# A change to a kernel

A Trainium2 kernel in raw Bass. Each change is traced through the code before it is run; then its result is given, and at the end why.

## The inputs

From the reference program:

~~~python
kernel_name = 'mk_seq_postln_d1_jaxref_r4_8f460c'
~~~

The reference program's inputs, by name, type and shape:

~~~text
L0_attn_x: float32 [1, 4096, 256]
L0_attn_Wd_q_w: float32 [256, 128]
L0_attn_Wd_q_b: float32 [128]
L0_attn_Wu_q_w: float32 [128, 256]
L0_attn_Wu_q_b: float32 [256]
L0_attn_Wq_r_w: float32 [128, 256]
L0_attn_Wq_r_b: float32 [256]
L0_attn_Wk_r_w: float32 [256, 256]
L0_attn_Wk_r_b: float32 [256]
L0_attn_Wd_kv_w: float32 [256, 128]
L0_attn_Wd_kv_b: float32 [128]
L0_attn_Wu_k_w: float32 [128, 256]
L0_attn_Wu_k_b: float32 [256]
L0_attn_Wu_v_w: float32 [128, 256]
L0_attn_Wu_v_b: float32 [256]
L0_attn_Wo_w: float32 [256, 256]
L0_attn_Wo_b: float32 [256]
L0_ffn_weight_int8: int8 [256, 256]
L0_ffn_weight_scale: float32 [256, 1]
L0_ffn_bias: float32 [256]
~~~

## The kernel

This version passes the check below. Parts that the changes do not touch are left out, as marked.

~~~python
import numpy as np
import concourse.bass as bass
from concourse import mybir
from contextlib import ExitStack
S = 4096
D = 256
DQ = 128
H = 16
HD = D // H
EPS = 1e-5
SCALE = 1.0 / float(np.sqrt(np.float32(H + DQ + DQ)))
CH = 512
NCH = S // CH
HALF = S // 2
TH = HALF // 128
NT = 2 * H
PAIRS = NT // 2
KT = S // 128
QB = HALF // CH
BATCHES1 = ((TH, 22), (22, 28), (28, KT))
BATCHES2 = ((0, 12), (12, 22), (22, KT))
UPPER = KT // 2
BY_VECTOR = (15, 30, 31)
FIRST_BY_VECTOR = (15,)
SLOTS, SLOT = 3, 2
BANKS = (6, 7)
RING = 24
def by_vector(t):
    return BY_VECTOR if t else FIRST_BY_VECTOR
def head_blocks(t):
    low, high = ([kt for kt in half if kt not in by_vector(t)] for half in (range(UPPER), range(UPPER, KT)))
    both = min(len(low), len(high))
    blocks = [b for n in range(both) for j in range(QB) for b in ((low[n], j), (high[n], j))]
    return blocks + [(kt, j) for kt in low[both:] + high[both:] for j in range(QB)]
HEAD_BLOCKS = [head_blocks(t) for t in range(NT)]
GROUPS = [(t, blocks[n:n + SLOT]) for t, blocks in enumerate(HEAD_BLOCKS) for n in range(0, len(blocks), SLOT)]
STEPS_ALL = len(GROUPS)
HEAD_STEP = [next(g for g, (of, _) in enumerate(GROUPS) if of == t) for t in range(NT)] + [STEPS_ALL]
TILES = [(t, kt) for t in range(NT) for kt in by_vector(t)]
CYCLES = len(TILES)
PLACE = {(t, kt, j): (g * SLOT + k) % RING for g, (t, blocks) in enumerate(GROUPS) for k, (kt, j) in enumerate(blocks)}
LAG = 4
VALUE_PHASES = (0, 1)
BLOCK_PHASES = (2, 1)
FIRST_BLOCKS = 14
BEFORE = 3
BEHIND = 4
VECTOR_LATE = 4
URGENT = 4
def value_steps(t):
    length = HEAD_STEP[t + 1] - HEAD_STEP[t]
    steps = []
    for k in range(KT):
        s = HEAD_STEP[t] + LAG + k * length // KT
        s = max(s, steps[-1] + 1 if steps else 0)
        while s % SLOTS not in VALUE_PHASES:
            s += 1
        steps.append(min(s, STEPS_ALL))
    return steps
VALUE_STEPS = [value_steps(t) for t in range(NT)]
TURN = [steps[0] for steps in VALUE_STEPS] + [STEPS_ALL]
def make_block_steps():
    steps = []
    for t in range(NT):
        first = TURN[t] + BEHIND if t else 0
        last = TURN[t + 1] - BEFORE if t + 1 < NT else STEPS_ALL - 20
        n = FIRST_BLOCKS if t == 0 else len(BY_VECTOR) * QB
        n = min(n, QB * CYCLES - len(steps))
        for k in range(n):
            s = first + (last - first) * k // (n - 1)
            s += s % SLOTS not in BLOCK_PHASES and k < n - 1
            steps.append(s)
    return steps
BLOCK_STEP = make_block_steps()
assert BLOCK_STEP == sorted(BLOCK_STEP) and len(BLOCK_STEP) == QB * CYCLES
COPY_AFTER = {FIRST_BLOCKS - 1 + len(BY_VECTOR) * QB * t: t for t in range(NT - 1)}
COPY_BLOCK = {t: n for n, t in COPY_AFTER.items()}
def value_bank(t):
    return BANKS[(t + 1) % 2]
def block_bank(n):
    return BANKS[sum(n > of for of in COPY_AFTER) % 2]
def make_values():
    at = [[] for _ in range(STEPS_ALL + 1)]
    for t in range(NT):
        places = {kt: [HEAD_STEP[t] + n // SLOT for n, (of, j) in enumerate(HEAD_BLOCKS[t]) if of == kt] for kt in range(KT)}
        scalar = sorted((at_steps[-1], at_steps[0], kt) for kt, at_steps in places.items() if at_steps)
        vector = []
        for kt in by_vector(t):
            last = QB * TILES.index((t, kt)) + 2 * QB - 1
            vector.append((BLOCK_STEP[last] + VECTOR_LATE if last < len(BLOCK_STEP) else STEPS_ALL, kt))
        for s in VALUE_STEPS[t]:
            urgent = scalar and scalar[0][1] + RING // SLOT - 1 < s + URGENT
            if vector and not urgent and (vector[0][0] <= s or not scalar):
                at[max(s, min(vector[0][0], STEPS_ALL))].append((t, vector.pop(0)[1]))
            else:
                s = max(s, min(scalar[0][0], STEPS_ALL))
                at[s].append((t, scalar.pop(0)[2]))
    return at
VALUES = make_values()
VALUE_ORDER = [v for at in VALUES for v in at]
assert [t for t, _ in VALUE_ORDER] == [t for t in range(NT) for _ in range(KT)]
VALUE_COUNT = {v: n + 1 for n, v in enumerate(VALUE_ORDER)}
def ring_need(g):
    before = g - RING // SLOT
    return max(VALUE_COUNT[GROUPS[before][0], kt] for kt, _ in GROUPS[before][1]) if before >= 0 else 0
HK = 3 * HD
PROJECT_CYCLE = next(c for c in range(CYCLES) if BLOCK_STEP[QB * c + QB - 1] >= HEAD_STEP[TH + 1])
PROJECT_STEP = {min(BLOCK_STEP[QB * (PROJECT_CYCLE + n) + QB - 1] + 3, BLOCK_STEP[QB * (PROJECT_CYCLE + n + 1)] - 1): n for n in range(TH)}
STATS_BLOCK = QB * (PROJECT_CYCLE + TH)
NORM_BLOCK = STATS_BLOCK + TH + 12
def project_bank(n):
    return block_bank(QB * (PROJECT_CYCLE + n) + QB - 1)
OT = value_bank(0)
assert len(PROJECT_STEP) == TH and NORM_BLOCK + TH + 8 < QB * CYCLES
KR = 6 * HD
KM = KR + 3
K_SCALE = 2.0 ** 6
Q_SCALE = float(np.float32(SCALE / np.log(2.0) * 2.0 ** 8))
UNIT = 2.0 ** 14
EXP_SCALE = float(np.float32(np.log(2.0) / UNIT))
SHIFT_K = -(2.0 ** 7)
LOWEST = -126.0 * UNIT
TO_BITS = 2.0 ** 23 / UNIT
LEAD = 0.013534166053898067
POLY = [float(np.float32(c / LEAD)) for c in
        (0.50996422, 0.31201605, 0.16661336, -0.0021252)]
V_SCALE = float(np.float32(LEAD / 2))
THETA = (np.float32(10000.0) ** (np.float32(-2.0) * np.arange(D // 2, dtype=np.float32))
         / np.float32(D // 2)).astype(np.float32)
TURNED = 32
assert not THETA[TURNED // 2:].any()
FRACTION = 0.55
SUM_LOW = 2.0 ** -88
SUM_HIGH = 2.0 ** 90
SHIFT_MOST = 126.0 / (1.0 - FRACTION) * FRACTION * UNIT / -SHIFT_K
SQUARE_MOST = 6.0e4 ** 2
MAGIC = 1.5 * 2.0 ** 23
W_DQ, W_DKV, W_KR, W_UK, W_QR, W_UQ, W_UV, W_O, W_END = np.cumsum(
    [0, 2 * DQ, 2 * DQ, 2 * D, D, D, D, D, 2 * D]).tolist()
B_DQ, B_DKV, B_KR, B_UK, B_QR, B_UQ, B_UV, B_END = 0, 1, 2, 4, 6, 8, 10, 12
def build(nc, xT_d, x_d, w_d, bias_d, rows_d, tab_d, sel_d, ident_d, w8_d, out_d,
          sum_low=SUM_LOW):
    fp32 = mybir.dt.float32
    fp16 = mybir.dt.float16
    bf16 = mybir.dt.bfloat16
    int32 = mybir.dt.int32
    ALU = mybir.AluOpType
    ACT = mybir.ActivationFunctionType
    AX = mybir.AxisListType.X
    ds = bass.ds
    ctx = ExitStack()
    with ctx:
        def sb(name, shape, dt):
            return ctx.enter_context(nc.sbuf_tensor(name, shape, dt))
        def sem(name):
            return ctx.enter_context(nc.semaphore(name))
        def dram(name, shape, dt):
            return nc.dram_tensor(name, shape, dt).ap()
        q_dram = dram("q_halves", [2, 2, D, HALF], fp16)
        k_dram = dram("k_halves", [2, D, S], fp16)
        q32_dram = dram("q_whole", [2, D, HALF], fp32)
        k32_dram = dram("k_whole", [D, S], fp32)
        m_dram = dram("row_shift", [2, H, HALF], fp16)
        v_dram = dram("head_values", [H, 128, KT * HD], fp32)
        o_dram = dram("head_out", [2, D, HALF], fp32)
        q_rows = q_dram.rearrange("a s (h r) c -> a (s h) r c", r=HD)
        k_rows = k_dram.rearrange("a (h r) c -> a h r c", r=HD)
        m_rows = m_dram.rearrange("s h c -> (s h) c")
        o_rows = o_dram.rearrange("s (h r) c -> (s h) r c", r=HD)
        q3_dram = dram("q_thirds", [3, 2, D, HALF], bf16)
        k3_dram = dram("k_thirds", [3, D, S], bf16)
        m3_dram = dram("row_shift_thirds", [3, 2, H, HALF], bf16)
        q3_rows = q3_dram.rearrange("a s (h r) c -> a (s h) r c", r=HD)
        k3_rows = k3_dram.rearrange("a (h r) c -> a h r c", r=HD)
        m3_rows = m3_dram.rearrange("a s h c -> a (s h) c")
        w = sb("w", [128, W_END], fp32)
        bias = sb("bias", [128, B_END], fp32)
        bias1 = sb("bias1", [128, 2], fp32)
        rows = sb("rows", [128, 4, D], fp32)
        bo, fb = (rows[:, n, :] for n in range(2))
        fs2 = rows[:, 2:4, :]
        sel32 = sb("sel32", [128, 2, H], fp32)
        sel = sb("sel", [128, 2, H], bf16)
        ident = sb("ident", [128, 128], fp32)
        identb = sb("identb", [128, 128], bf16)
        zero_row = sb("zero_row", [1, CH], bf16)
        ones = sb("ones", [128, 128], fp32)
        bv_wide = sb("bv_wide", [128, 2, 128], fp32)
        w8 = sb("w8", [128, 2, D], int32)
        wscaled = w[:, 0:2 * D].rearrange("p (c n) -> p c n", c=2)
        wparts = [w[:, (2 + n) * D:(3 + n) * D].bitcast(bf16).rearrange("p (c n) -> p c n", c=2) for n in range(3)]
        assert 5 * D <= W_UV
        ctkv = sb("ctkv", [128, S], fp32)
        Kst = [sb(f"Kst{p}", [128, HALF], fp16) for p in range(2)]
        Qst = [sb(f"Qst{p}", [128, HALF], fp16) for p in range(2)]
        Vh = [sb(f"Vh{p}", [128, KT, 2 * HD], fp32) for p in range(2)]
        pool_a = sb("parts_or_sums", [128, 4 * 3 * CH], fp32)
        parts = {n: [pool_a[:, (2 * m + p) * 2 * CH:(2 * m + p + 1) * 2 * CH].bitcast(fp16)
                     .rearrange("p (a k c) -> p a k c", a=2, k=2) for p in range(2)] for m, n in enumerate("kq")}
        shift = pool_a[0:H, 8 * CH:8 * CH + HALF].bitcast(fp16)
        o_raw, turned, row_inv = (pool_a[:, n * CH:(n + 1) * CH] for n in range(3))
        o_norm = [pool_a[:, (3 + p) * CH:(4 + p) * CH] for p in range(2)]
        few = CH // 32
        sum_inv = sb("sum_inv", [128, few], fp32)
        sums_ok = sb("sums_ok", [128, few], fp32)
        range_ok = sb("range_ok", [H, 4], fp32)
        small = sb("small", [128, 10], fp32)
        absmax = sb("absmax", [128, 6], fp32)
        xs = sb("xs", [128, 2], fp32)
        flag = sb("flag", [1, 1], int32)
        kmax = sb("kmax", [H, 6], fp32)
        gmax = sb("gmax", [128, H], fp32)
        grest = sb("grest", [H, 128], fp32)
        gpart = sb("gpart", [H, 3, 128], bf16)
        bn = sb("bn", [128, 32, 6], fp32)
        mv = sb("mv", [128, 32, 2], fp32)
        rstd = sb("rstd", [128, 32], fp32)
        nmr = sb("nmr", [128, 32], fp32)
        minus_half = sb("minus_half", [128, TH], fp32)
        arena = sb("arena", [128, 30 * 1024], fp32)
        def cut(at, shape, dt=fp32):
            n = int(np.prod(shape)) // (2 if dt in (bf16, fp16) else 1)
            a = arena[:, at:at + n]
            if dt != fp32:
                a = a.bitcast(dt)
            if len(shape) == 2:
                a = a.rearrange("p (a b) -> p a b", b=shape[1])
            return a
        K1 = 1024
        C = {n: [cut((2 * m + p) * K1, (2, CH)) for p in range(2)] for m, n in enumerate("kq")}
        A = {n: [cut(4 * K1 + (2 * m + p) * CH, (CH,)) for p in range(2)] for m, n in enumerate("kq")}
        B = {n: [cut(6 * K1 + (2 * m + p) * CH, (CH,))[0:TURNED, :] for p in range(2)] for m, n in enumerate("kq")}
# ... lines 233 to 237 left out
        V = arena[:, 22 * K1:30 * K1].rearrange("p (h t r) -> p h t r", h=H, r=HD)
        RING_A, RING_B = 24, 5
        def ring(at, n=1):
            if at < RING_A:
                return arena[:, at * CH:(at + n) * CH]
            return pool_a[:, (RING_B + at - RING_A) * CH:(RING_B + at - RING_A + n) * CH]
        assert RING_A % SLOT == 0 and RING_B + RING - RING_A <= 12
        bits = arena[:, 12 * K1:14 * K1]
        mantissa = arena[:, 14 * K1:16 * K1]
        power = arena[:, 16 * K1:18 * K1]
        poly = [arena[:, (18 + 2 * p) * K1:(20 + 2 * p) * K1] for p in range(2)]
        Y = cut(22 * K1, (KT, D))
# ... lines 250 to 252 left out
        Z = [ctkv[:, :].rearrange("p (t n) -> p t n", n=D), cut(4 * K1, (TH, D))]
# ... lines 254 to 259 left out
        def heads_out(half, k, at, n, rows=slice(0, 128)):
            if half == 0:
                return ctkv[rows, k * HALF + at:k * HALF + at + n]
            return (pool_a[:, 5 * CH:5 * CH + HALF], bits)[k][rows, at:at + n]
        PS = ctx.enter_context(nc.psum_tensor("PS", [128, 8 * CH], fp32))
        def bank(b, n=1):
            return PS[:, b * CH:(b + n) * CH]
        s_w = sem("first_weights_in")
        s_w2 = sem("other_weights_in")
# ... lines 269 to 287 left out
        s_bo = sem("value_bias_projected")
        s_bo2 = sem("out_bias_made")
        s_wp = sem("ffn_weight_part_step")
        s_range = sem("range_step")
# ... lines 292 to 326 left out
        class Attention:
            def __init__(self, tag):
                self.stack = [sem(f"{tag}stack_in{p}") for p in range(2)]
                self.vh = [sem(f"{tag}head_values_in{p}") for p in range(2)]
                self.qk = sem(f"{tag}scores")
                self.exp = sem(f"{tag}exps")
                self.pv = sem(f"{tag}value_products")
                self.norm = sem(f"{tag}normalised_step")
# ... lines 335 to 343 left out
                self.sd = sem(f"{tag}deviations")
                self.rs = sem(f"{tag}inverse_deviations")
                self.z = sem(f"{tag}tiles_normed")
                self.zb = sem(f"{tag}normed_plus_bias")
                self.am = sem(f"{tag}quarter_abs_max")
        fast, full = Attention("a_"), Attention("f_")
        b_qk = sem("block_scores")
        b_bits = sem("block_bits")
        b_split = sem("bits_split")
        b_poly = sem("polynomial_step")
        b_exp = sem("vector_exps")
        p_proj = sem("first_tiles_projected")
        p_added = sem("first_residuals_added")
        p_rs = sem("first_inverse_deviations")
        PV0, QK0, NORM0 = 2 * KT, 2, 14
        NSTEP = 7
        EV0, ST0, RP0 = 8, 16, 12
        GRP = 8
        STEPS = 8
        ROPE = 6
        E0 = EV0 + GRP * NCH
        VALUE_BANKS = [4, 5, 6, 7, 4, 5, 6, 7, 0, 1, 2, 3, 4, 5, 6, 7]
        def load_stack(sp, s, t, par):
            h = t % H
            for half in range(2):
                low = 64 * half
                for at, first, n in ((0, 0, 2), (2, 0, 1)):
                    sp.dma_start(Kst[par][low + HD * at:low + HD * (at + n), :],
                                 k_rows[first:first + n, ds(h, 1), :, half * HALF:(half + 1) * HALF]
                                 .rearrange("a h r c -> (a h) r c")).then_inc(s, 16)
                for at, first, n in ((0, 0, 1), (1, 0, 2)):
                    sp.dma_start(Qst[par][low + HD * at:low + HD * (at + n), :],
                                 q_rows[first:first + n, ds(t, 1), :, :]
                                 .rearrange("a h r c -> (a h) r c")).then_inc(s, 16)
        def load_shift(sp, s, t, par):
            for half in range(2):
                sp.dma_start(Qst[par][64 * half + HK:64 * half + HK + 1, :], m_rows[ds(t, 1), :]).then_inc(s, 16)
        STACK_INC = 10 * 16
        NOT_FIRST = [kt for kt in BY_VECTOR if kt not in FIRST_BY_VECTOR]
        assert NOT_FIRST == list(range(KT - len(NOT_FIRST), KT))
        ONES_ALL = 3 + len(by_vector(0)) + len(by_vector(1)) + 1
        def load_values(sp, s, t, par):
            sp.dma_start(Vh[par][:, :, 0:HD],
                         v_dram[ds(t % H, 1), :, :].rearrange("a p (t r) -> (a p) t r", r=HD)).then_inc(s, 16)
        def load_thirds(sp, s, t):
            h = t % H
            def head_rows(src, at, first, n, copies):
                part = src[first:first + n, ds(at, 1), :, :].rearrange("a h r c -> (a h) r c")
                return part if n == copies else part.broadcast_to([copies, HD, part.shape[2]])
            first = 0
            for n in (3, 2, 1):
                sp.dma_start(K3[HD * first:HD * (first + n), :], head_rows(k3_rows, h, 0, n, n)).then_inc(s, 16)
                sp.dma_start(Q3[HD * first:HD * (first + n), :], head_rows(q3_rows, t, 3 - n, 1, n)).then_inc(s, 16)
                first += n
        def store_head(sp, a, t, count, par):
            sp.wait_ge(a.norm, NORM0 + NSTEP * count + 5)
            for j in range(QB):
                sp.dma_start(o_rows[ds(t, 1), :, j * CH:(j + 1) * CH].rearrange("a r c -> (a r) c"),
                             o_norm[par][32 * j:32 * j + HD, :]).then_inc(a.out[par], 16)
        def attention_sync(sp, a, first, end):
            for t in range(first, end):
                par = t % 2
                sp.wait_ge(a.qk, QK0 + HEAD_STEP[t + 1])
                load_stack(sp, a.stack[par], t + 2, par)
                load_shift(sp, a.stack[par], t + 2, par)
                store_head(sp, a, t, t, par)
                load_values(sp, a.vh[par], t + 2, par)
        def load_heads(sp, a, half, parts, until):
            for par in range(2):
                sp.wait_ge(a.out[par], 1 + 16 * QB * until // 2)
            for k, rows in parts:
                sp.dma_start(heads_out(half, k, 0, HALF, rows),
                             o_dram[half, k * 128 + rows.start:k * 128 + rows.stop, :]).then_inc(a.heads[half], 16)
        EVERY, MOST = slice(0, 128), slice(0, 128 - 2 * HD)
        def last_heads(sp, a):
            for par in range(2):
                first = 128 - (2 - par) * HD
                sp.wait_ge(a.norm, NORM0 + NSTEP * (NT - 2 + par) + 5)
                for j in range(QB):
                    sp.dma_start(heads_out(1, 1, j * CH, CH, slice(first, first + HD)),
                                 o_norm[par][32 * j:32 * j + HD, :]).then_inc(a.last, 16)
        def attention_tensor(pe, a):
            def score_block(out, par, kt, j):
                low = 64 * (kt // UPPER)
                at = kt % UPPER * 128
                return nc.tensor.matmul(out, Kst[par][low:low + HK + 1, at:at + 128],
                                        Qst[par][low:low + HK + 1, j * CH:(j + 1) * CH], start=True, stop=True)
            def scores(g):
                t, blocks = GROUPS[g]
                if g == HEAD_STEP[t]:
                    pe.wait_ge(a.stack[t % 2], STACK_INC * (t // 2 + 1))
                for k, (kt, j) in enumerate(blocks):
                    last = score_block(bank(g % SLOTS * SLOT + k), t % 2, kt, j)
                last.then_inc(a.qk, 1)
            def block(n):
                c, j = divmod(n, QB)
                t, kt = TILES[c]
                if j == 0 and kt == by_vector(t)[0]:
                    pe.wait_ge(a.stack[t % 2], STACK_INC * (t // 2 + 1))
                if j == 0 and PROJECT_CYCLE < c <= PROJECT_CYCLE + TH:
                    pe.wait_ge(p_added, c - PROJECT_CYCLE)
                if n - 1 in COPY_AFTER:
                    pe.wait_ge(a.norm, NORM0 + NSTEP * COPY_AFTER[n - 1] + 1)
                if n:
                    pe.wait_ge(b_bits, n)
                score_block(bank(block_bank(n)), t % 2, kt, j).then_inc(b_qk, 1)
            def values(t, kt):
                first, last_kt = VALUE_ORDER[KT * t][1], VALUE_ORDER[KT * t + KT - 1][1]
                if kt == first:
                    pe.wait_ge(a.vh[t % 2], 16 * (t // 2 + 1))
                    if t:
                        pe.wait_ge(b_bits, COPY_BLOCK[t - 1] + 1)
                    if t == 2:
                        pe.wait_ge(s_ones, ONES_ALL)
                vector = kt in by_vector(t)
                if vector:
                    c = TILES.index((t, kt))
                    pe.wait_ge(b_exp, c + 1)
                for j in range(QB):
                    at = None if vector else PLACE[t, kt, j]
                    moving = poly[c % 2][:, j * CH:(j + 1) * CH] if vector else ring(at)
                    last = nc.tensor.matmul(bank(value_bank(t))[32 * j:32 * j + 32, :],
                                            Vh[t % 2][:, kt, :], moving, start=kt == first, stop=kt == last_kt)
                last.then_inc(a.pv, 1)
            def project_first(n):
                if n == 0:
                    pe.wait_ge(a.heads[0], 16 * 2)
                    pe.wait_ge(a.yb, KT)
                pe.wait_ge(b_bits, QB * (PROJECT_CYCLE + n + 1))
                project_tile(n, bank(project_bank(n))[:, 0:D]).then_inc(p_proj, 1)
            bias_out()
            for g in range(SLOTS):
                scores(g)
            for s in range(STEPS_ALL + 1):
                if s < STEPS_ALL:
                    pe.wait_ge(a.exp, s + 1)
                if s + SLOTS < STEPS_ALL:
                    scores(s + SLOTS)
                for n, at in enumerate(BLOCK_STEP):
                    if at == s:
                        block(n)
                if s in PROJECT_STEP:
                    project_first(PROJECT_STEP[s])
                for t, kt in VALUES[s]:
                    values(t, kt)
        def bias_out():
            for k in range(2):
                last = nc.tensor.matmul(PS[:, OT * CH:OT * CH + D], bv_wide[:, k, :],
                                        w[:, W_O + k * D:W_O + (k + 1) * D], start=k == 0, stop=k == 1)
            last.then_inc(s_bo, 1)
        def project_tile(t, out, cs=(0, 1), starts=True, stops=True):
            for c in cs:
                last = nc.tensor.matmul(out, heads_out(t // TH, c, t % TH * 128, 128),
                                        w[:, W_O + c * D:W_O + (c + 1) * D], start=c == 0 and starts, stop=c == 1 and stops)
            return last
        PROJECT = (5, 6, 7)
        def project_half(pe, a, half):
            pe.wait_ge(a.heads[half], 16 * 2)
            for g in range(TH // 2):
                n = TH // 2 * half + g
                if g >= len(PROJECT):
                    pe.wait_ge(a.added, n - len(PROJECT) + 1)
                for k in range(2):
                    at = PROJECT[g % len(PROJECT)] * CH + k * D
                    last = project_tile(2 * n + k, PS[:, at:at + D])
                last.then_inc(a.proj, 1)
            pe.wait_ge(a.added, TH // 2 * (half + 1))
        def serial_attention_tensor(pe, a):
            with pe.Fori(0, NT) as t:
                pe.wait_ge(a.stack[0], 7 * 16 * (t + 1))
                pe.wait_ge(a.vh[0], 16 * (t + 1))
                for kt in range(KT):
                    pe.wait_ge(a.exp, 1 + KT * t + kt)
                    for j in range(QB):
                        last = nc.tensor.matmul(bank(j), K3[0:KM, kt * 128:(kt + 1) * 128],
                                                Q3[0:KM, j * CH:(j + 1) * CH], start=True, stop=True)
                    last.then_inc(a.qk, 1)
                    pe.wait_ge(a.exp, 1 + KT * t + kt + 1)
                    if kt == 0:
                        pe.wait_ge(a.norm, NORM0 + NSTEP * t - NSTEP + 1)
                    for j in range(QB):
                        last = nc.tensor.matmul(PS[32 * j:32 * j + 32, OT * CH:(OT + 1) * CH],
                                                Vh[0][:, kt, :], P3[:, j * CH:(j + 1) * CH],
                                                start=kt == 0, stop=kt == KT - 1)
                    last.then_inc(a.pv, 1)
        def serial_attention_scalar(act, a):
            with act.Fori(0, NT) as t:
                for kt in range(KT):
                    act.wait_ge(a.qk, QK0 + KT * t + kt + 1)
                    act.wait_ge(a.pv, PV0 + KT * t + kt)
                    nc.scalar.activation(P3, bank(0, QB), ACT.Exp, scale=EXP_SCALE,
                                         bias=small[:, 8 + (kt in BY_VECTOR):9 + (kt in BY_VECTOR)]).then_inc(a.exp, 1)
        def serial_attention_vector(dve, a):
            with dve.Fori(0, NT // 2) as i:
                for par in range(2):
                    norm(dve, a, 2 * i + par, i, par)
        def serial_attention_sync(sp, a):
            def one(t, par):
                sp.wait_ge(a.qk, QK0 + KT * t)
                load_thirds(sp, a.stack[0], t)
                sp.dma_start(Q3[KR:KM, :],
                             m3_rows[:, ds(t, 1), :].rearrange("a b c -> a (b c)")).then_inc(a.stack[0], 16)
                sp.wait_ge(a.pv, PV0 + KT * t)
                load_values(sp, a.vh[0], t, 0)
                store_head(sp, a, t, t, par)
            for t in range(NT // 2):
                one(t, t % 2)
            load_heads(sp, a, 0, ((0, EVERY), (1, EVERY)), H)
            for t in range(NT // 2, NT):
                one(t, t % 2)
            for par in range(2):
                sp.wait_ge(a.out[par], 1 + 16 * QB * PAIRS)
            for k in range(2):
                sp.dma_start(heads_out(1, k, 0, HALF), o_dram[1, k * 128:(k + 1) * 128, :]).then_inc(a.heads[1], 16)
        def add_tiles(dve, a, n, b):
            y2 = Y[:, 2 * n:2 * n + 2, :]
            dve.wait_ge(a.proj, n + 1)
            nc.vector.tensor_tensor(y2, bank(b).rearrange("p (a b) -> p a b", a=2), y2, ALU.add).then_inc(a.added, 1)
        def add_half(dve, a, half):
            for g in range(TH // 2):
                add_tiles(dve, a, TH // 2 * half + g, PROJECT[g % len(PROJECT)])
        def tile_stats(s, n):
            for t in (2 * n, 2 * n + 1):
                nc.vector.bn_stats(bn[:, t, :], Y[:, t, :]).then_inc(s, 1)
        def tile_moments(s, n):
            for t in (2 * n, 2 * n + 1):
                nc.vector.bn_aggr(mv[:, t, :], bn[:, t, :]).then_inc(s, 1)
        def stats(dve, a, tiles):
            for t in tiles:
                nc.vector.bn_stats(bn[:, t, :], Y[:, t, :]).then_inc(a.bn, 1)
            dve.wait_ge(a.bn, tiles[-1] + 1)
            for t in tiles:
                nc.vector.bn_aggr(mv[:, t, :], bn[:, t, :]).then_inc(a.mv, 1)
        def deviation(s, first, end):
            nc.scalar.activation(rstd[:, first:end], mv[:, first:end, 1], ACT.Sqrt, bias=small[:, 6:7]).then_inc(s, 1)
        def inverse(dve, s, count, first, end):
            nc.vector.reciprocal(rstd[:, first:end], rstd[:, first:end]).then_inc(s, 1)
            dve.wait_ge(s, count + 1)
            nc.vector.scalar_tensor_tensor(out=nmr[:, first:end], in0=mv[:, first:end, 0], scalar=-1.0,
                                           in1=rstd[:, first:end], op0=ALU.mult, op1=ALU.mult).then_inc(s, 1)
        def norm_by_vector(s, tiles):
            for t in tiles:
                nc.vector.tensor_scalar(Y[:, t, :], Y[:, t, :], rstd[:, t:t + 1], nmr[:, t:t + 1],
                                        ALU.mult, ALU.add).then_inc(s, 1)
        def norm_by_scalar(s, tiles):
            for t in tiles:
                nc.scalar.activation(Y[:, t, :], Y[:, t, :], ACT.Identity, bias=nmr[:, t:t + 1],
                                     scale=rstd[:, t:t + 1]).then_inc(s, 1)
        def largest(s, q):
            nc.vector.tensor_reduce(absmax[:, q:q + 1], Y[:, 8 * q:8 * q + 8, :].rearrange("p t n -> p (t n)"),
                                    AX, ALU.max, apply_absolute_value=True).then_inc(s, 1)
        def add_out_bias(s):
            for t in range(KT):
                nc.gpsimd.tensor_tensor(Y[:, t, :], Y[:, t, :], bo, ALU.add).then_inc(s, 1)
        def add_ffn_bias(s, half, first=0, end=TH):
            for t in range(first, end):
                nc.gpsimd.tensor_tensor(Z[half][:, t, :], Y[:, TH * half + t, :], fb, ALU.add).then_inc(s, 1)
        def scale_and_round(engine, part, s):
            engine.tensor_scalar(qf[:, part * 1024:(part + 1) * 1024],
                                 Y[:, 4 * part:4 * part + 4, :].rearrange("p t n -> p (t n)"), xs[:, 1:2], MAGIC,
                                 ALU.mult, ALU.add).then_inc(s, 1)
        def attention_scalar(act, a):
            waited = 0
            for g, (t, blocks) in enumerate(GROUPS):
# ... lines 608 to 611 left out
                k, at = len(blocks), g * SLOT % RING
                if at == RING_A and g < RING:
                    act.wait_ge(s_m, 16 * 2)
                    act.wait_ge(a.stack[1], STACK_INC)
                nc.scalar.activation(ring(at, k), bank(g % SLOTS * SLOT, k),
                                     ACT.Exp, scale=EXP_SCALE).then_inc(a.exp, 1)
        def norm(dve, a, count, i, par):
            norm_copy(dve, a, count, OT)
            norm_rest(dve, a, count, i, par)
        def norm_copy(dve, a, count, b):
            dve.wait_ge(a.pv, PV0 + KT * count + KT)
            nc.vector.tensor_copy(o_raw, bank(b)).then_inc(a.norm, 1)
        def norm_rest(dve, a, count, i, par):
            base = NORM0 + NSTEP * count
            dve.wait_ge(a.norm, base + 1)
            nc.vector.transpose(turned, o_raw).then_inc(a.norm, 1)
# ... lines 628 to 642 left out
        def block_bits(dve, n, j):
            dve.wait_ge(b_qk, n + 1)
            nc.vector.tensor_scalar(bits[:, j * CH:(j + 1) * CH].bitcast(int32), bank(block_bank(n)), LOWEST, TO_BITS,
                                    ALU.max, ALU.mult).then_inc(b_bits, 1)
        def split_bits(dve, n):
            dve.wait_ge(b_bits, QB * (n + 1))
            if n:
                dve.wait_ge(b_exp, n)
            nc.vector.tensor_scalar(mantissa.bitcast(int32), bits.bitcast(int32), 0x007FFFFF, 0x3F800000,
                                    ALU.bitwise_and, ALU.bitwise_or).then_inc(b_split, 1)
            nc.vector.tensor_scalar(power.bitcast(int32), bits.bitcast(int32), 0x7F800000, 0x40000000,
                                    ALU.bitwise_and, ALU.bitwise_xor).then_inc(b_split, 1)
        def poly_step(dve, a, c, j):
            t = poly[c % 2]
            if j == 0:
# ... lines 658 to 660 left out
                nc.vector.scalar_tensor_tensor(out=t, in0=mantissa, scalar=POLY[3], in1=mantissa,
                                               op0=ALU.add, op1=ALU.mult).then_inc(b_poly, 1)
            else:
                dve.wait_ge(b_poly, 3 * c + j)
                last = nc.vector.scalar_tensor_tensor(out=t, in0=t, scalar=POLY[3 - j],
                                                      in1=power if j == 3 else mantissa,
                                                      op0=ALU.add, op1=ALU.mult)
                last.then_inc(b_exp if j == 3 else b_poly, 1)
        def attention_vector(dve, a, hooks):
            for c in range(CYCLES):
                for j in range(QB):
                    n = QB * c + j
                    if j == 0 and c:
                        dve.wait_ge(b_split, 2 * c)
                    block_bits(dve, n, j)
# ... lines 676 to 681 left out
                    if n in hooks:
                        hooks[n]()
                if 0 <= c - PROJECT_CYCLE < TH:
                    add_first(dve, c - PROJECT_CYCLE)
                split_bits(dve, c)
            for j in range(QB):
# ... lines 688 to 690 left out
        def add_first(dve, n):
            dve.wait_ge(p_proj, n + 1)
            nc.vector.tensor_tensor(Y[:, n, :], bank(project_bank(n))[:, 0:D], Y[:, n, :], ALU.add).then_inc(p_added, 1)
        block_ = ctx.enter_context(nc.Block())
        @block_.sync
        def _(sp):
            def load_x(c, par):
                sp.dma_start(xT[par], xT_d[:, ds(c * CH, CH)].rearrange("(k p) c -> p k c", k=2)).then_inc(s_x[par], 16)
            def load_tables(c, par):
                sp.dma_start(tab[par], tab_d[:, :, ds(c * CH, CH)]).then_inc(s_tab[par], 16)
# ... lines 701 to 710 left out
            def store_parts(half, ii, par):
                c = 4 * half + 2 * ii + par
                def chunk_of(dst):
                    return dst.rearrange("(k p) c -> p k c", k=2)
                def q_chunk(src):
                    return src[ds(half, 1), :, ds((2 * ii + par) * CH, CH)].rearrange("a f c -> (a f) c")
                sp.wait_ge(s_dve, ST0 + STEPS * c + 7)
                for part in range(2):
# ... lines 719 to 726 left out
            def next_chunk(c, par):
                sp.wait_ge(s_mm, GRP * c + 5)
                load_x(c + 2, par)
                sp.wait_ge(s_rope, RP0 + ROPE * (c + 1))
                load_tables(c + 2, par)
# ... lines 732 to 771 left out
            with sp.If(bad == 1):
                for half in range(2):
                    for cc in range(NCH // 2):
                        for m, n in enumerate("kq"):
# ... lines 776 to 778 left out
                            if n == "k":
                                src = k32_dram[:, ds(c * CH, CH)]
                            else:
                                src = q32_dram[half, :, cc * CH:(cc + 1) * CH]
                            sp.dma_start(whole, src.rearrange("(k p) c -> p k c", k=2)).then_inc(t_in, 16)
                            sp.wait_ge(t_step, 1 + 5 * at + 5)
                            for part in range(3):
                                if n == "k":
                                    dst = k3_dram[part, :, ds(c * CH, CH)]
                                else:
                                    dst = q3_dram[part, half, :, cc * CH:(cc + 1) * CH]
                                sp.dma_start(dst.rearrange("(k p) c -> p k c", k=2), thirds[part]).then_inc(t_out, 16)
# ... lines 791 to 804 left out
                sp.wait_ge(full.heads[1], 16 * 2)
            def store(ready, count, first, end):
                sp.wait_ge(ready, count)
                sp.dma_start(out_d[first * 128:end * 128, :].rearrange("(t p) n -> p t n", p=128),
                             Y[:, first:end, :]).then_inc(e_out, 16)
# ... lines 810 to 817 left out
        def _(pe):
            pe.wait_ge(s_w, 48)
            def project(e, out_bank, lhsT, rhs):
                for k, (l, r) in enumerate(zip(lhsT, rhs)):
                    last = nc.tensor.matmul(bank(out_bank), l, r, start=k == 0, stop=k == len(lhsT) - 1)
                last.then_inc(s_mm, 1)
            with pe.Fori(0, NCH // 2) as i:
                for par in range(2):
# ... lines 826 to 829 left out
                    def wcut(at, k=0, width=0, lo=0):
                        return w[:, at + k * width + lo:at + k * width + lo + 128]
                    def group(e, lhsT, rhs):
                        pe.wait_ge(s_ev, EV0 + GRP * (c - 1) + e + 1)
                        project(e, e, lhsT, rhs)
# ... lines 835 to 845 left out
            def make_values(first, end, evacuated):
                for n in range(first, end):
                    pe.wait_ge(s_ev, E0 + evacuated[n - first])
                    for k in range(2):
                        kt = 2 * n + k
                        at = VALUE_BANKS[n] * CH + k * D
                        last = nc.tensor.matmul(PS[:, at:at + D], ctkv[:, kt * 128:(kt + 1) * 128],
                                                w[:, W_UV:W_UV + D], start=True, stop=True)
                    last.then_inc(s_mm, 1)
            def lengths(n, half, first_bank):
                for c in range(NCH // 2):
                    for k in range(2):
                        at = half * HALF + c * CH
                        last = nc.tensor.matmul(PS[0:H, (first_bank + c) * CH:(first_bank + c + 1) * CH], sel[:, k, :],
                                                sq[n][:, k, at:at + CH], start=k == 0, stop=k == 1)
                last.then_inc(s_len, 1)
            DONE = ST0 + STEPS * NCH
# ... lines 863 to 885 left out
            attention_tensor(pe, fast)
            pe.wait_ge(fast.exp, STEPS_ALL)
            pe.wait_ge(fast.heads[1], 16)
            pe.wait_ge(b_bits, QB * CYCLES)
            late = TH + 2 * value_bank(NT - 1)
            for t in [t for t in range(TH, KT) if t not in (late, late + 1)] + [late, late + 1]:
                if t == late:
                    pe.wait_ge(fast.norm, NORM0 + NSTEP * (NT - 1) + 1)
# ... lines 894 to 932 left out
            def transposes(n):
                pe.wait_ge(e_qi, n + 1)
                if n >= 4:
                    pe.wait_ge(e_qt, n - 3)
                tb = bank(n % 4).bitcast(bf16)
                for c in range(2):
                    for t in range(4):
                        at = (c * 4 + t) * 128
                        last = nc.tensor.transpose(tb[:, at:at + 128], qi[:, 4 * n + t, c * 128:(c + 1) * 128],
                                                   identb[:, :])
                last.then_inc(e_tr, 1)
# ... lines 944 to 962 left out
        def _(act):
# ... lines 964 to 968 left out
            with act.Fori(0, NCH // 2) as i:
                for par in range(2):
# ... lines 971 to 978 left out
                    for e in range(GRP):
                        if e in free:
                            act.wait_ge(s_dve, ST0 + STEPS * c - 2 * STEPS + free[e])
                        if e in (3, 6):
                            act.wait_ge(s_parts["k" if e == 3 else "q"][par], 1 + 48 * i)
                        act.wait_ge(s_mm, GRP * c + e + 1)
                        nc.scalar.activation(dst[e], bank(e), ACT.Identity, bias=bs[e], scale=scales[e]).then_inc(s_ev, 1)
                        if e in (3, 6):
                            n = "k" if e == 3 else "q"
                            act.wait_ge(s_ev, EV0 + GRP * c + e)
                            act.wait_ge(s_rope, RP0 + ROPE * c - 2 * ROPE + (3 if n == "k" else 6))
                            for o in range(2):
                                act.dma_start(B[n][par][1 - o:TURNED:2, :],
                                              A[n][par][o:TURNED:2, :]).then_inc(s_swap[n][par], 16)
            def values_out(first, end):
                for n in range(first, end):
                    act.wait_ge(s_mm, GRP * NCH + n + 1)
                    b = VALUE_BANKS[n]
                    for k in range(2):
                        kt = 2 * n + k
                        last = nc.scalar.activation(
                            V[:, :, kt, :], PS[:, b * CH + k * D:b * CH + (k + 1) * D].rearrange("p (h r) -> p h r", r=HD),
                            ACT.Copy, scale=V_SCALE if kt in BY_VECTOR else 1.0)
                    last.then_inc(s_ev, 1)
            def shifts(half, first_bank):
                act.wait_ge(s_len, 3 + half)
                act.wait_ge(s_dve, ST0 + STEPS * NCH + 4)
                nc.scalar.activation(shift[:, half * HALF:(half + 1) * HALF],
                                     PS[0:H, first_bank * CH:first_bank * CH + HALF], ACT.Sqrt,
                                     scale=kmax[:, 3:4]).then_inc(s_shift, 1)
# ... lines 1009 to 1017 left out
            for b, (first, end) in enumerate(BATCHES1):
                act.wait_ge(fast.mv, end)
                deviation(fast.sd, first, end)
                if b != 1:
                    n = min(b, 1)
                    act.wait_ge(fast.rs, 2 * n + 2)
                    norm_by_scalar(e_fin, range(*BATCHES1[n]))
# ... lines 1025 to 1059 left out
        def _(pool):
# ... lines 1061 to 1087 left out
            nc.gpsimd.tensor_copy(Vh[1][:, :, 0:HD], V[:, 1, :, :]).then_inc(s_v0, 1)
            pool.wait_ge(s_bo2, 1)
            pool.wait_ge(fast.y, 16)
            add_out_bias(fast.yb)
# ... lines 1092 to 1118 left out
        def _(dve):
# ... lines 1120 to 1129 left out
            for p in range(2):
                dve.sem_inc(fast.vh[p], 16)
            dve.sem_inc(full.exp, 1)
            dve.sem_inc(fast.proj, TH // 2)
            dve.sem_inc(fast.added, TH // 2)
# ... lines 1135 to 1179 left out
            dve.wait_ge(s_dve, base + 2)
            nc.vector.tensor_tensor(kmax[:, 2:3], kmax[:, 0:1], kmax[:, 1:2], ALU.max).then_inc(s_dve, 1)
            dve.wait_ge(s_dve, base + 3)
            nc.vector.tensor_scalar(kmax[:, 3:4], kmax[:, 2:3], FRACTION ** 2 / SHIFT_K ** 2, None, ALU.mult).then_inc(s_dve, 1)
# ... lines 1184 to 1187 left out
            dve.wait_ge(s_bo, 1)
            nc.vector.tensor_tensor(bo, PS[:, OT * CH:OT * CH + D], bo, ALU.add).then_inc(s_bo2, 1)
            def check_range():
                dve.wait_ge(s_range, 2)
# ... lines 1192 to 1194 left out
                dve.wait_ge(s_range, 5)
                nc.vector.tensor_tensor(kmax[:, 4:5], kmax[:, 4:5], kmax[:, 5:6], ALU.max).then_inc(s_range, 1)
                dve.wait_ge(s_range, 6)
                nc.vector.tensor_tensor(kmax[:, 4:5], kmax[:, 4:5], kmax[:, 3:4], ALU.mult).then_inc(s_range, 1)
# ... lines 1199 to 1206 left out
            def ffn_weights():
                nc.vector.tensor_tensor(wscaled, w8[:, :, :], fs2, ALU.mult).then_inc(s_wp, 1)
                for n in range(3):
                    dve.wait_ge(s_wp, 2 * n + 1)
                    nc.vector.tensor_copy(wparts[n], wscaled).then_inc(s_wp, 1)
                    if n < 2:
                        dve.wait_ge(s_wp, 2 * n + 2)
                        nc.vector.tensor_tensor(wscaled, wscaled, wparts[n], ALU.subtract).then_inc(s_wp, 1)
            def first_stats(n):
                if n < TH:
                    nc.vector.bn_stats(bn[:, n, :], Y[:, n, :]).then_inc(fast.bn, 1)
                if n:
                    dve.wait_ge(fast.bn, n)
                    nc.vector.bn_aggr(mv[:, n - 1, :], bn[:, n - 1, :]).then_inc(fast.mv, 1)
            def first_norms(n):
                if n == 0:
                    dve.wait_ge(p_rs, 4)
                norm_by_vector(fast.z, (n,))
            def first_largest(q):
                dve.wait_ge(fast.z, 8 * q + 8)
                largest(fast.am, q)
# ... lines 1228 to 1231 left out
            attention_vector(dve, fast, hooks)
            nc.vector.tensor_reduce(small[:, 0:1], sums_ok[:, :], AX, ALU.min).then_inc(s_bad, 1)
            dve.wait_ge(s_bad, 1)
            nc.vector.tensor_scalar(small[:, 1:2], small[:, 0:1], -1.0, 1.0, ALU.mult, ALU.add).then_inc(s_bad, 1)
# ... lines 1236 to 1249 left out
            dve.wait_ge(s_count, 1)
            nc.vector.tensor_scalar(flag[:, :], PS[0:1, 0:1], 1.0, None, ALU.min).then_inc(s_flag, 1)
            dve.wait_ge(fast.sd, 3)
            inverse(dve, fast.rs, 4, *BATCHES1[2])
# ... lines 1254 to 1301 left out
            def largest_of_four(n, first):
                nc.vector.tensor_reduce(absmax[:, 2 + n:3 + n], Y[:, first:first + 4, :].rearrange("p t n -> p (t n)"),
                                        AX, ALU.max, apply_absolute_value=True).then_inc(e_am, 1)
            dve.wait_ge(fast.am, 2)
            dve.wait_ge(e_fin, 4)
# ... lines 1307 to 1318 left out
            nc.vector.tensor_scalar(small[0:1, 4:5], small[0:1, 3:4], 1.0 / 127.0, EPS,
                                    ALU.mult, ALU.max).then_inc(e_sc, 1)
            dve.wait_ge(e_sc, 2)
            nc.vector.reciprocal(small[0:1, 5:6], small[0:1, 4:5]).then_inc(e_sc, 1)
# ... lines 1323 to 1351 left out
_A = "L0_attn_"
_F = "L0_ffn_"
def kernel(**inputs):
    import concourse.bacc as bacc
    from concourse.bass_utils import run_bass_kernel_spmd
    def get(name):
        return np.asarray(inputs[name])
    def fold(m):
        return m.reshape(-1, 128, m.shape[1]).transpose(1, 0, 2).reshape(128, -1)
    def columns(b):
        return b.reshape(-1, 128).T
    x = get(_A + "x").reshape(S, D)
    angle = (np.arange(S, dtype=np.float32)[None, :] * np.repeat(THETA[:TURNED // 2], 2)[:, None]).astype(np.float32)
    sign = np.tile(np.float32([-1, 1]), TURNED // 2)[:, None]
# ... lines 1366 to 1385 left out
    for name, a in arrays.items():
        given[name + "_dram"] = a = np.ascontiguousarray(a)
        args.append(nc.dram_tensor(name + "_dram", a.shape, mybir.dt.from_np(a.dtype), kind="ExternalInput").ap())
    args.append(nc.dram_tensor("out", (S, D), mybir.dt.float32, kind="ExternalOutput").ap())
    build(nc, *args)
    r = run_bass_kernel_spmd(nc, [given], core_ids=[0])
    return r.results[0]["out"].reshape(1, S, D)
~~~

## The check

Each version is built for the chip and then run in the instruction-level simulator with its race detector on. The run must end, and the outputs must be finite and agree with the reference within bounds. A version can fail by a data race, a semaphore race, a deadlock, NaN or inf, wrong values, a read of memory that it has not written, or a refusal by the build. The simulator fills memory that was never written with NaN and refuses most reads of bytes that still belong to an earlier tile.

## Change 1, to the kernel above

~~~diff
--- before.py
+++ after.py
@@ -40,25 +40,22 @@
 CYCLES = len(TILES)
 PLACE = {(t, kt, j): (g * SLOT + k) % RING for g, (t, blocks) in enumerate(GROUPS) for k, (kt, j) in enumerate(blocks)}
 LAG = 4
-VALUE_PHASES = (0, 1)
-BLOCK_PHASES = (2, 1)
 FIRST_BLOCKS = 14
 BEFORE = 3
 BEHIND = 4
-VECTOR_LATE = 4
+VECTOR_LATE = 6
 URGENT = 4
 def value_steps(t):
     length = HEAD_STEP[t + 1] - HEAD_STEP[t]
     steps = []
     for k in range(KT):
         s = HEAD_STEP[t] + LAG + k * length // KT
-        s = max(s, steps[-1] + 1 if steps else 0)
-        while s % SLOTS not in VALUE_PHASES:
-            s += 1
-        steps.append(min(s, STEPS_ALL))
+        steps.append(min(s | 1, STEPS_ALL))
     return steps
 VALUE_STEPS = [value_steps(t) for t in range(NT)]
 TURN = [steps[0] for steps in VALUE_STEPS] + [STEPS_ALL]
+def values_planned(s):
+    return sum(steps.count(s) for steps in VALUE_STEPS)
 def make_block_steps():
     steps = []
     for t in range(NT):
@@ -68,7 +65,9 @@
         n = min(n, QB * CYCLES - len(steps))
         for k in range(n):
             s = first + (last - first) * k // (n - 1)
-            s += s % SLOTS not in BLOCK_PHASES and k < n - 1
+            s |= 1
+            while values_planned(s) > 1:
+                s += 2
             steps.append(s)
     return steps
 BLOCK_STEP = make_block_steps()
@@ -105,7 +104,8 @@
     return max(VALUE_COUNT[GROUPS[before][0], kt] for kt, _ in GROUPS[before][1]) if before >= 0 else 0
 HK = 3 * HD
 PROJECT_CYCLE = next(c for c in range(CYCLES) if BLOCK_STEP[QB * c + QB - 1] >= HEAD_STEP[TH + 1])
-PROJECT_STEP = {min(BLOCK_STEP[QB * (PROJECT_CYCLE + n) + QB - 1] + 3, BLOCK_STEP[QB * (PROJECT_CYCLE + n + 1)] - 1): n for n in range(TH)}
+PROJECT_STEP = {min(range(BLOCK_STEP[QB * (PROJECT_CYCLE + n) + QB - 1] + 2, BLOCK_STEP[QB * (PROJECT_CYCLE + n + 1)], 2),
+                    key=values_planned): n for n in range(TH)}
 STATS_BLOCK = QB * (PROJECT_CYCLE + TH)
 NORM_BLOCK = STATS_BLOCK + TH + 12
 def project_bank(n):
@@ -474,18 +474,18 @@
             bias_out()
             for g in range(SLOTS):
                 scores(g)
-            for s in range(STEPS_ALL + 1):
-                if s < STEPS_ALL:
-                    pe.wait_ge(a.exp, s + 1)
-                if s + SLOTS < STEPS_ALL:
-                    scores(s + SLOTS)
+            for s in range(1, STEPS_ALL + 2, 2):
+                pe.wait_ge(a.exp, min(s + 1, STEPS_ALL))
+                for g in range(s + 2, min(s + 4, STEPS_ALL)):
+                    scores(g)
                 for n, at in enumerate(BLOCK_STEP):
                     if at == s:
                         block(n)
                 if s in PROJECT_STEP:
                     project_first(PROJECT_STEP[s])
-                for t, kt in VALUES[s]:
-                    values(t, kt)
+                for at in VALUES[s - 1:s + 1]:
+                    for t, kt in at:
+                        values(t, kt)
         def bias_out():
             for k in range(2):
                 last = nc.tensor.matmul(PS[:, OT * CH:OT * CH + D], bv_wide[:, k, :],
~~~

### Trace

1. Hunks in order.
 - Constants: `VALUE_PHASES` and `BLOCK_PHASES` are deleted; `VECTOR_LATE` goes from 4 to 6.
 - `value_steps`: each step becomes `min(s | 1, STEPS_ALL)`, and duplicates are now allowed.
 - `values_planned(s)` is new and counts planned value steps at s.
 - `make_block_steps`: steps are made odd and moved on by 2 where two values are planned. This feeds `BLOCK_STEP` and, through `VALUES`, the order on banks 6 and 7.
 - `PROJECT_STEP`: the least loaded odd step between two blocks.
 - PE loop: s = 1, 3, ..., 1861, with one `a.exp` wait per two groups, two `scores`, then blocks, projection, and the values of two list entries. It touches banks 0 to 7 and a.qk, a.exp, b_qk, p_proj, a.pv.

2. Sizes. QB = 4. Head 0 has 124 blocks, so 62 steps; every other head has 116, so 58 steps. STEPS_ALL = 62 + 31*58 = 1860. All HEAD_STEP values are even. CYCLES = 1 + 93 = 94, which makes 376 blocks.

3. Do the score banks get overwritten early? Groups 0, 1, 2 are issued before the loop. At s = 1 the wait is exp >= 2, then groups 3 and 4 reuse the banks of groups 0 and 1. At general s, groups s+2 and s+3 reuse those of s-1 and s, and `pe.wait_ge(a.exp, min(s + 1, STEPS_ALL))` covers groups 0..s. s = 1857 issues only 1859; s = 1859 and 1861 issue none. All 1860 groups are issued once. The wait at s needs group s, and s+1 is already issued. Closed.

4. Are all values visited? `VALUES[s - 1:s + 1]` gives indices 0,1 then 2,3, and finally index 1860 at s = 1861. The list has 1861 entries. A value at x runs in iteration x|1, which has waited at least as far as before, so no ring read runs ahead of its exp. `BLOCK_STEP` and `PROJECT_STEP` must hold only odd numbers, or blocks would be lost; this is tested next.

5. Value steps for t >= 1, as offsets from HEAD_STEP: 5, 5, 7, 9, ..., every odd number to 61, with 5, 23 and 43 doubled: 29 + 3 = 32. Head 0: 5, 5, 7, ..., 65. The next head begins at 67 = 62 + 5. Head 31 clips offsets 59 and 61 to 1860. TURN[1] = 67, and TURN[t] = HEAD_STEP[t] + 5.

6. Block steps. Head 0: 1, 7 (moved from 5), 9, 15, 19, 25, 29, 35, 39, 45, 49, 55, 59, 65. A head t >= 1, before adjustment: 9, 13, 18, 22, 27, 32, 36, 41, 46, 50, 55, 60. After it: 9, 13, 19, 25 (23 is doubled), 27, 33, 37, 41, 47, 51, 55, 61. Head 31 gets two: 1811 and 1841. Total 14 + 30*12 + 2 = 376, sorted, distinct and odd. The assert holds.

7. Does `VALUE_ORDER` stay grouped by head? Vector times for t >= 1: last blocks 12t-1, 12t+3, 12t+7 lie at offsets -7, 13, 33; plus 6 gives -1, 19, 39. Placement: tile 15 at 5, kt 0 at 5, 16 at 7, 1 at 9, 17 at 11, 2 at 13, 18 at 15, 3 at 17. At 19 kt 19 has first 12; urgent asks 12 + 11 < 23, false, so tile 30 goes at 19. Then 19 at 21, 4 and 20 at 23, and so on; at 39 urgent asks 32 + 11 < 43, false, so tile 31 goes at 39, then 24 at 41, ending with 14 at 61. Nothing passes 61. Head 0 puts tile 15 at 41 and ends at 65. Head 31 puts tile 30 at 45, kt 14 and tile 31 at 1860. The assert holds.

8. Can PE and ACT deadlock over the ring? Group g reuses group g-12. A pair starts at an even a; group a+12 is first demanded in iteration a+13, so its values must be issued by iteration a+11. Tightest placements: kt 19, a = 12, at 21 against 23; kt 24, a = 32, at 41 against 43. Head 0: kt 25, a = 36, at 43 against 47. The last single, kt 14, a = 56, runs at 61 against 67. Closed for every group. The ACT wait lines are left out; `ring_need` states the count it is built for.

9. Does `values` for a vector tile wait on work PE has not enabled? `pe.wait_ge(b_exp, c + 1)` needs the last poly step of c, taken alongside cycle c+1's blocks. Those end at -7, 13, 33; the reads come at 5, 19, 39. For the reuse of `poly[c % 2]`, poly c+2 starts near block 4c+12, at offsets 19, 37, 55, after the values at 5, 19, 39. Parts of attention_vector and poly_step are left out, but the block-indexed order on DVE is unchanged. At the end, tile 92 is read at 1847 after block 375 at 1841; tile 93 at 1860 needs no further block, since the tail loop finishes it. Closed.

10. Banks 6 and 7 at a head turn. COPY_BLOCK[t] = 13 + 12t is issued at HEAD_STEP[t+1] + 3; values of t end in that same iteration, after the block. The first value of t+1, at +5, waits `b_bits, COPY_BLOCK[t - 1] + 1` with its own t; that block is out. It writes the bank the block left, and DVE has read it. The next block, at +9, waits the norm copy, which waits all pv of head t, issued at +3. Both orders exist and form no cycle. For t = 0: block 13 at 65, last values 65, values(1) at 67. The copy reads value_bank(t) while PE may write only the other bank, so the PSUM bank collision in the Trainium skill's PSUM page does not arise.

11. Projection. HEAD_STEP[17] = 990; block 203 is at 983, block 207 at 1003, so PROJECT_CYCLE = 51. The gaps after blocks 207, 211, 215 are 13 to 19, 33 to 37, 51 to 55: ranges {15, 17}, {35}, {53}. None is empty, so `min` does not fail, and keys are odd and distinct. The bank is that of the preceding block; `b_bits` is waited before it, and `p_added` before the next cycle's first block. No COPY block falls in the gap. The first projection waits heads[0]; its place among block indices, which drive the DVE hooks, is still between 207 and 208. The SP lines that call load_heads for `fast` are left out, but load_heads waits `a.out`, which comes behind the norm waits of store_head, and those follow block order, not step numbers.

12. Stacks. SP overwrites Kst/Qst[t%2] after `a.qk` reaches QK0 + HEAD_STEP[t+1]. The last block using stack t is 12t+3, at offset 13, long before group HEAD_STEP[t+1]-1 is issued at iteration HEAD_STEP[t+1]-3. The tensor engine page says MATMULs complete in program order, so qk covers that read. Blocks of head t+1 start at offset 19, whose stack load follows qk >= HEAD_STEP[t], already met. Vh reload follows norm step 5, hence all pv. Closed.

13. Weighing. Score slots, ring deadlines, bank turns, poly buffers, projection gaps and both schedule asserts close by numbers. The riskiest change is the paired exp wait against ring reuse, closed by the value at 21 against deadline 23, and at 41 against 43. What remains is risk in the left-out lines only. The forecast is a pass.

Verdict before the run: it passes the check (chance of passing: 90 in 100).

### Result

The version failed with a data race.

~~~text
PsumBankConflict: PSUM bank conflict (core 0): PE WRITE(PS) and the earlier DVE READ(PS) both use PSUM bank 7, partitions 0-31, and nothing orders them: the earlier instruction is DVE instruction #86 and engine PE is only synchronized with DVE instructions through #85.
Prior Instruction I-17648 : DVE TensorTensor wait:S[value_bias_projected]>=1 out=[dt.float32@rows_set:[[1024, 128], [1, 256]]] in=[dt.float32@PS_set+3584:[[4096, 128], [1, 256]], dt.float32@rows_set:[[1024, 128], [1, 256]]] op=AluOpType.add  update:S[out_bias_made]++1
Current Instruction I-1675 :  PE Matmult wait:S[a_head_values_in0]>=16 out=[dt.float32@PS_set+3584:[[4096, 32], [1, 512]]] in=[dt.float32@arena_set:[[30720, 128], [1, 512]], dt.float32@Vh0_set:[[1024, 128], [1, 32]]] start_tensor_calc=True stop_tensor_calc=False tile_size=(128, 32) tile_position=(0, 0) 
~~~

## Trying a fix

The first `values` matmul of head 0 (PE, I-1675) writes bank 7 while DVE #86 (I-17648), which signals `value_bias_projected`'s consumer, still reads it; PE has only seen DVE through #85. `bias_out` and `value_bank(0)` share OT, bank 7, and for t = 0 `values` waits only `a.vh`. Before the change, TURN[1] = 66 put block 1 at 63 // 13 = 4, and blocks precede values within step 4, so `pe.wait_ge(b_bits, n)` incidentally ordered #86. Now `while values_planned(s) > 1` moves block 1 from 5 to 7, while head 0's first value runs at 5. A repair must order that read before this write. Waiting `b_bits` for 1 there restores the lost wait and keeps the schedule; step 10 examined only later turns.

~~~diff
--- before.py
+++ after.py
@@ -452,6 +452,5 @@
                 if kt == first:
                     pe.wait_ge(a.vh[t % 2], 16 * (t // 2 + 1))
-                    if t:
-                        pe.wait_ge(b_bits, COPY_BLOCK[t - 1] + 1)
+                    pe.wait_ge(b_bits, COPY_BLOCK[t - 1] + 1 if t else 1)
                     if t == 2:
                         pe.wait_ge(s_ones, ONES_ALL)
~~~

Block 0 is issued at step 1, so the first `b_bits` increment needs nothing from the value at step 5 and no cycle forms. DVE performs it after the bias read, hence bank 7 is free. The second increment needs block 1, issued after the new wait, so the count is safe. Later heads keep their counts. The remaining risk is a second fault behind this one, likely in left-out ring, poly or hook waits; the counts of steps 8 to 11 make a pass more likely. Chance of passing: 85 in 100.

The patched version passed the check.

The pass confirms that the missing order was the fault. Waiting `b_bits` for 1 cures it and keeps the new schedule, but it also holds head 0's first value for block 0's conversion; waiting `s_bo2` for 1 would name the bias read itself. The first cause says that DVE #86 "signals `value_bias_projected`'s consumer"; it waits on that semaphore and increments `out_bias_made`. The patched version was not run on a chip.

## Why change 1 failed

The deciding rule is in the Trainium skill's PSUM page: two engines on one bank and quadrant are not arbitrated, so a semaphore must order them. The passing kernel had that order only through block 1's `b_bits` wait, whose increment comes from a DVE instruction behind the bias read on a FIFO queue. A chip has the same missing order: a late read could collide or pick up head values in `bo`. Whether timing would hide it was not run.

The trace in hindsight. Step 10 is the gap. It traced bank turns for later heads, citing `b_bits, COPY_BLOCK[t - 1] + 1`, and never asked who last used the bank before head 0's values. That wait stands under `if t:`, so head 0 had none. The step's closing claim that the bank collision does not arise holds for the turns between heads and is false for head 0's first value. The earlier user is printed: `bo` is computed from `PS[:, OT * CH:OT * CH + D]`.

The numbers needed were already on the page. Step 6 gave block 1 at "7 (moved from 5)", and step 5 gave the value steps of head 0 as 5, 5, 7. Nobody compared them with the kernel before the change, where block 1 and the first value shared step 4 and the block went first. Step 1 listed banks 0 to 7 without naming `bias_out`.

Step 13 ranked ring reuse as the riskiest access and left all remaining risk to omitted lines, though this fault lies in printed ones. The recounts of head 0's block steps and of its doubled value step agree with the code.

To carry over. When a change re-times instructions on one engine's queue, check the first use of each PSUM bank against its set-up user, and see whether the order came only from a neighbour's wait that has now moved behind it.
